# A change to a kernel

A Trainium2 kernel in raw Bass. Each change is traced through the code before it is run; then its result is given, and at the end why.

## The inputs

From the reference program:

~~~python
kernel_name = 'mk_rec_standalone_d1_rec_r8_39ea29'
_drawn_inputs = setup_inputs
def setup_inputs(seed: int=0):
    np.random.seed(seed)
    _w = jnp.asarray
    def _rec_inputs():
        import jax
        import jax.numpy as jnp
        _rk = jax.random.key(seed)
        r_features = jax.random.uniform(jax.random.fold_in(_rk, 1), (512, 2, 5128), jnp.float32, 0.0, 1)
        r_stm = 0.00782532 + 1.00527 * jax.random.normal(jax.random.fold_in(_rk, 2), (512, 2, 1), jnp.float32)
        return (r_features, r_stm)
    r_features, r_stm = _rec_inputs()
    def _L0_rec_setup():
        import jax, jax.numpy as jnp
        import numpy as np
        B, P, NUM_FEATURES, M = (512, 2, 5128, 512)
        key = jax.random.key(seed)
        ks = jax.random.split(key, 8)
        return {'features': jax.random.uniform(ks[0], (B, P, NUM_FEATURES), dtype=jnp.float32), 'stm': jax.random.normal(ks[1], (B, P, 1), dtype=jnp.float32), 'W_ft': jax.random.normal(ks[2], (M, NUM_FEATURES), dtype=jnp.float32) * 0.01, 'b_ft': jax.random.normal(ks[3], (M,), dtype=jnp.float32) * 0.01, 'W1': jax.random.normal(ks[4], (32, 2 * M), dtype=jnp.float32) * 0.05, 'b1': jax.random.normal(ks[5], (32,), dtype=jnp.float32) * 0.05, 'W2': jax.random.normal(ks[6], (1, 32), dtype=jnp.float32) * 0.1, 'b2': jax.random.normal(ks[7], (1,), dtype=jnp.float32) * 0.1}
    _L0_rec_all = _L0_rec_setup()
    _L0_rec_in = {k: v for k, v in _L0_rec_all.items() if k in ('W_ft', 'b_ft', 'W1', 'b1', 'W2', 'b2')}
    del _L0_rec_all
    return {'r_features': r_features, 'r_stm': r_stm, 'L0_rec_W_ft': _L0_rec_in['W_ft'], 'L0_rec_b_ft': _L0_rec_in['b_ft'], 'L0_rec_W1': _L0_rec_in['W1'], 'L0_rec_b1': _L0_rec_in['b1'], 'L0_rec_W2': _L0_rec_in['W2'], 'L0_rec_b2': _L0_rec_in['b2']}
def setup_inputs(seed=0):
    import zlib
    import numpy as np
    out = dict(_drawn_inputs(seed))
    spreads = {}
    factors = {'L0_rec_b_ft': 2.8}
    for name, (base, spread) in spreads.items():
        noise = np.random.default_rng([zlib.crc32(name.encode()), seed]).standard_normal(out[name].shape)
        drawn = base * np.exp(spread * noise) if base else spread * noise
        out[name] = jnp.asarray(drawn.astype(out[name].dtype))
    for name, factor in factors.items():
        out[name] = (out[name] * factor).astype(out[name].dtype)
    return out
~~~

## The kernel

This version passes the check below.

~~~python
import concourse.bass as bass
from concourse import mybir
from contextlib import ExitStack
def feature_mlp_kernel(
    nc: bass.Bass,
    wx: bass.AP,
    b_ft: bass.AP,
    stm: bass.AP,
    w1: bass.AP,
    b1: bass.AP,
    w2b2: bass.AP,
    out: bass.AP,
):
    fp32 = mybir.dt.float32
    fp32r = mybir.dt.float32r
    ALU = mybir.AluOpType
    ACT = mybir.ActivationFunctionType
    P = 128
    F, COLS = wx.shape
    M = b_ft.shape[0] * b_ft.shape[1]
    ROWS = stm.shape[1]
    BATCH = ROWS // 2
    N = 512
    MT = M // P
    HALVES = ROWS // N
    BANKS = MT * HALVES
    H2 = w1.shape[2]
    BT = BATCH // P
    TILES = F // P
    REST = F - TILES * P
    RING = 4
    GROUPS = TILES // RING
    REST_PARTS = 3
    QUAD = 32
    assert COLS == M + ROWS and TILES == GROUPS * RING and BATCH == N and REST <= QUAD
    ctx = ExitStack()
    with ctx:
        def sb(name, shape, dt=fp32):
            return ctx.enter_context(nc.sbuf_tensor(name, shape, dt))
        def sem(name):
            return ctx.enter_context(nc.semaphore(name))
        raw = sb("raw", [P, RING, COLS])
        high = sb("high", [P, RING, COLS], fp32r)
        low = sb("low", [P, RING, COLS], fp32r)
        rest_raw = sb("rest_raw", [REST_PARTS * QUAD, COLS])
        rest = sb("rest", [REST_PARTS * QUAD, COLS], fp32r)
        b_ft_sb = sb("b_ft_sb", [P, MT])
        stm_sb = sb("stm_sb", [P, ROWS])
        w1_sb = sb("w1_sb", [P, BANKS, H2])
        b1_sb = sb("b1_sb", [1, H2])
        ones = sb("ones", [1, P])
        w2b2_sb = sb("w2b2_sb", [P, 1, H2 + 1])
        scaled = sb("scaled", [P, BANKS, N])
        l1 = sb("l1", [P, BANKS, N])
        l2 = sb("l2", [P, BT, H2 + 1])
        weighted = sb("weighted", [P, BT, H2 + 1])
        y = sb("y", [P, BT])
        acc = [ctx.enter_context(nc.psum_tensor(f"acc{b}", [P, N], fp32)) for b in range(BANKS)]
        l2_acc = acc[0][:, 0:BT * H2]
        raw_loaded = [sem(f"raw_loaded{s}") for s in range(RING)]
        first_w_loaded = sem("first_w_loaded")
        rest_cleared = sem("rest_cleared")
        rest_loaded = sem("rest_loaded")
        rest_high_ready = sem("rest_high_ready")
        rest_ready = sem("rest_ready")
        high_ready = sem("high_ready")
        low_ready = sem("low_ready")
        tile_used = sem("tile_used")
        constants_loaded = sem("constants_loaded")
        ones_ready = sem("ones_ready")
        bank_done = sem("bank_done")
        scaled_ready = sem("scaled_ready")
        l1_ready = sem("l1_ready")
        l2_done = sem("l2_done")
        l2_ready = sem("l2_ready")
        weighted_ready = sem("weighted_ready")
        y_ready = sem("y_ready")
        stored = sem("stored")
        CONSTANTS = 5
        HEAD = M + N
        def parts_of(tile):
            return tile + 2
        def tile_rows(tile):
            return wx[bass.ds(tile * P, P), :]
        block = ctx.enter_context(nc.Block())
        @block.sync
        def _(sp):
            sp.dma_start(raw[:, 0, 0:HEAD], wx[0:P, 0:HEAD]).then_inc(first_w_loaded, 16)
            sp.dma_start(raw[:, 0, HEAD:COLS], wx[0:P, HEAD:COLS]).then_inc(raw_loaded[0], 16)
            sp.wait_ge(rest_cleared, 1)
            for part in range(REST_PARTS):
                sp.dma_start(rest_raw[part * QUAD:part * QUAD + REST, :], wx[TILES * P:F, :])\
                  .then_inc(rest_loaded, 16)
            for slot in range(1, RING):
                sp.dma_start(raw[:, slot, :], tile_rows(slot)).then_inc(raw_loaded[slot], 16)
            with sp.Fori(1, GROUPS) as g:
                for slot in range(RING):
                    sp.wait_ge(low_ready, g * RING + parts_of(slot - RING))
                    sp.dma_start(raw[:, slot, :], tile_rows(g * RING + slot)).then_inc(raw_loaded[slot], 16)
            sp.wait_ge(y_ready, 1)
            sp.dma_start(out.rearrange("(p t) o -> p (t o)", t=BT), y[:, :]).then_inc(stored, 16)
            sp.wait_ge(stored, 16)
        @block.gpsimd
        def _(pool):
            pool.memset(rest_raw[:, :], 0.0).then_inc(rest_cleared, 1)
            pool.dma_start(b_ft_sb[:, :], b_ft).then_inc(constants_loaded, 16)
            pool.dma_start(stm_sb[:, :], stm.to_broadcast([P, ROWS])).then_inc(constants_loaded, 16)
            pool.dma_start(w1_sb[:, :, :], w1).then_inc(constants_loaded, 16)
            pool.dma_start(b1_sb[:, :], b1).then_inc(constants_loaded, 16)
            pool.dma_start(w2b2_sb[:, 0, :], w2b2.to_broadcast([P, H2 + 1])).then_inc(constants_loaded, 16)
            pool.memset(ones[:, :], 1.0).then_inc(ones_ready, 1)
            pool.memset(l2[:, :, H2:H2 + 1], 1.0).then_inc(ones_ready, 1)
        @block.scalar
        def _(act):
            act.wait_ge(first_w_loaded, 16)
            act.activation(high[:, 0, 0:HEAD], raw[:, 0, 0:HEAD], ACT.Copy).then_inc(high_ready, 1)
            act.wait_ge(raw_loaded[0], 16)
            act.activation(high[:, 0, HEAD:COLS], raw[:, 0, HEAD:COLS], ACT.Copy).then_inc(high_ready, 1)
            act.wait_ge(rest_loaded, 16 * REST_PARTS)
            act.activation(rest[:, :], rest_raw[:, :], ACT.Copy).then_inc(rest_high_ready, 1)
            for slot in range(1, RING):
                act.wait_ge(raw_loaded[slot], 16)
                act.activation(high[:, slot, :], raw[:, slot, :], ACT.Copy).then_inc(high_ready, 1)
            with act.Fori(1, GROUPS) as g:
                for slot in range(RING):
                    act.wait_ge(raw_loaded[slot], g * 16 + 16)
                    act.wait_ge(tile_used, g * RING + slot - RING + 1)
                    act.activation(high[:, slot, :], raw[:, slot, :], ACT.Copy).then_inc(high_ready, 1)
        @block.vector
        def _(dve):
            def split_low(slot, a, b):
                return dve.tensor_tensor(low[:, slot, a:b], raw[:, slot, a:b],
                                         high[:, slot, a:b].bitcast(fp32), ALU.subtract)
            dve.wait_ge(high_ready, 1)
            split_low(0, 0, HEAD).then_inc(low_ready, 1)
            dve.wait_ge(high_ready, 2)
            split_low(0, HEAD, COLS).then_inc(low_ready, 1)
            dve.wait_ge(rest_high_ready, 1)
            for part, a, b in ((1, 0, M), (2, M, COLS)):
                rows = slice(part * QUAD, (part + 1) * QUAD)
                dve.tensor_tensor(rest[rows, a:b], rest_raw[rows, a:b],
                                  rest[rows, a:b].bitcast(fp32), ALU.subtract).then_inc(rest_ready, 1)
            for slot in range(1, RING):
                dve.wait_ge(high_ready, parts_of(slot))
                split_low(slot, 0, COLS).then_inc(low_ready, 1)
            with dve.Fori(1, GROUPS) as g:
                for slot in range(RING):
                    dve.wait_ge(high_ready, g * RING + parts_of(slot))
                    split_low(slot, 0, COLS).then_inc(low_ready, 1)
            dve.wait_ge(constants_loaded, 16 * CONSTANTS)
            for bank in range(BANKS):
                half, m = divmod(bank, MT)
                dve.wait_ge(bank_done, bank + 1)
                dve.scalar_tensor_tensor(scaled[:, bank, :], acc[bank][:, :], b_ft_sb[:, m:m + 1],
                                         stm_sb[:, half * N:(half + 1) * N], ALU.add, ALU.mult)\
                   .then_inc(scaled_ready, 1)
                dve.wait_ge(scaled_ready, bank + 1)
                dve.tensor_scalar(l1[:, bank, :], scaled[:, bank, :], 0.0, 1.0, ALU.max, ALU.min)\
                   .then_inc(l1_ready, 1)
            dve.wait_ge(l2_done, 1)
            dve.wait_ge(ones_ready, 2)
            dve.tensor_scalar(l2[:, :, 0:H2], l2_acc.rearrange("p (t n) -> p t n", t=BT), 0.0, 1.0,
                              ALU.max, ALU.min).then_inc(l2_ready, 1)
            dve.wait_ge(l2_ready, 1)
            dve.tensor_tensor(weighted[:, :, :], l2[:, :, :], w2b2_sb[:, :, :].to_broadcast([P, BT, H2 + 1]),
                              ALU.mult).then_inc(weighted_ready, 1)
            dve.wait_ge(weighted_ready, 1)
            dve.reduce_sum(y[:, :], weighted[:, :, :], axis=mybir.AxisListType.X).then_inc(y_ready, 1)
        @block.tensor
        def _(pe):
            def product(bank, w, x, start=False, stop=False):
                half, m = divmod(bank, MT)
                return pe.matmul(acc[bank][:, :], w[:, m * P:(m + 1) * P],
                                 x[:, M + half * N:M + (half + 1) * N], start=start, stop=stop)
            def three_products(slot, bank, start=False, stop=False):
                product(bank, high[:, slot, :], high[:, slot, :], start=start)
                product(bank, high[:, slot, :], low[:, slot, :])
                return product(bank, low[:, slot, :], high[:, slot, :], stop=stop)
            def block_of_m(slot, m):
                for x in (high, low):
                    for half in range(HALVES):
                        product(half * MT + m, high[:, slot, :], x[:, slot, :])
                for half in range(HALVES):
                    last = product(half * MT + m, low[:, slot, :], high[:, slot, :])
                return last
            def feature_tile(slot):
                for m in range(MT):
                    last = block_of_m(slot, m)
                last.then_inc(tile_used, 1)
            for half in range(HALVES):
                pe.wait_ge(high_ready, half + 1)
                for m in range(MT):
                    product(half * MT + m, high[:, 0, :], high[:, 0, :], start=True)
            for half in range(HALVES):
                pe.wait_ge(low_ready, half + 1)
                for m in range(MT):
                    product(half * MT + m, high[:, 0, :], low[:, 0, :])
                    last = product(half * MT + m, low[:, 0, :], high[:, 0, :])
            last.then_inc(tile_used, 1)
            pe.wait_ge(rest_ready, 2)
            for bank in range(BANKS):
                product(bank, rest[:, :], rest[:, :])
            for slot in range(1, RING):
                pe.wait_ge(low_ready, parts_of(slot))
                feature_tile(slot)
            with pe.Fori(1, GROUPS - 1) as g:
                for slot in range(RING):
                    pe.wait_ge(low_ready, g * RING + parts_of(slot))
                    feature_tile(slot)
            def second_layer(bank):
                pe.wait_ge(l1_ready, bank + 1)
                for t in range(BT):
                    last = pe.matmul(l2_acc[:, t * H2:(t + 1) * H2], l1[:, bank, t * P:(t + 1) * P],
                                     w1_sb[:, bank, :], start=False,
                                     stop=bank == BANKS - 1 and t == BT - 1)
                return last
            for bank in range(BANKS):
                for slot in range(RING):
                    pe.wait_ge(low_ready, (GROUPS - 1) * RING + parts_of(slot))
                    last = three_products(slot, bank, stop=slot == RING - 1)
                last.then_inc(bank_done, 1)
                if bank == 1:
                    pe.wait_ge(scaled_ready, 1)
                    pe.wait_ge(ones_ready, 2)
                    pe.wait_ge(constants_loaded, 16 * CONSTANTS)
                    pe.matmul(l2_acc.rearrange("p (t n) -> p t n", t=BT), ones[:, :],
                              b1_sb[:, :].rearrange("o (t n) -> o t n", t=1).to_broadcast([1, BT, H2]),
                              start=True, stop=False)
                if bank >= 1:
                    second_layer(bank - 1)
            second_layer(BANKS - 1).then_inc(l2_done, 1)
def kernel(r_features, r_stm, L0_rec_W_ft, L0_rec_b_ft, L0_rec_W1, L0_rec_b1, L0_rec_W2, L0_rec_b2):
    import numpy as np
    import concourse.bacc as bacc
    from concourse.bass_utils import run_bass_kernel_spmd
    x, s, w_ft, b_ft, w1, b1, w2, b2 = (np.asarray(a) for a in (
        r_features, r_stm, L0_rec_W_ft, L0_rec_b_ft, L0_rec_W1, L0_rec_b1, L0_rec_W2, L0_rec_b2))
    batch, sides, features = x.shape
    m = w_ft.shape[0]
    p = 128
    t = batch // p
    x_t = x.reshape(p, t, sides, features).transpose(3, 2, 1, 0).reshape(features, sides * batch)
    stm = s.reshape(p, t, sides).transpose(2, 1, 0).reshape(1, sides * batch)
    arrays = {
        "wx": np.concatenate([w_ft.T, x_t], axis=1),
        "b_ft": b_ft.reshape(m // p, p).T,
        "stm": stm,
        "w1": w1.reshape(w1.shape[0], sides * m // p, p).transpose(2, 1, 0),
        "b1": b1.reshape(1, -1),
        "w2b2": np.concatenate([w2, b2.reshape(1, 1)], axis=1),
    }
    arrays = {name: np.ascontiguousarray(a) for name, a in arrays.items()}
    nc = bacc.Bacc("TRN2", target_bir_lowering=False, num_devices=1)
    args = [nc.dram_tensor(name, a.shape, mybir.dt.from_np(a.dtype), kind="ExternalInput").ap()
            for name, a in arrays.items()]
    out = nc.dram_tensor("y_out", (batch, 1), mybir.dt.float32, kind="ExternalOutput").ap()
    feature_mlp_kernel(nc, *args, out)
    r = run_bass_kernel_spmd(nc, [arrays], core_ids=[0])
    return r.results[0]["y_out"]
~~~

## The check

Each version is built for the chip and then run in the instruction-level simulator with its race detector on. The run must end, and the outputs must be finite and agree with the reference within bounds. A version can fail by a data race, a semaphore race, a deadlock, NaN or inf, wrong values, a read of memory that it has not written, or a refusal by the build. The simulator fills memory that was never written with NaN and refuses most reads of bytes that still belong to an earlier tile.

## Change 1, to the kernel above

~~~diff
--- before.py
+++ after.py
@@ -13,6 +13,7 @@
 ):
     fp32 = mybir.dt.float32
     fp32r = mybir.dt.float32r
+    bf16 = mybir.dt.bfloat16
     ALU = mybir.AluOpType
     ACT = mybir.ActivationFunctionType
     P = 128
@@ -28,11 +29,16 @@
     BT = BATCH // P
     TILES = F // P
     REST = F - TILES * P
-    RING = 4
+    RING = 5
     GROUPS = TILES // RING
+    CLOSING = 4
     REST_PARTS = 3
     QUAD = 32
+    WARM_UPS = 8
+    W0 = N
+    X0 = (0, N + M)
     assert COLS == M + ROWS and TILES == GROUPS * RING and BATCH == N and REST <= QUAD
+    assert CLOSING < RING
     ctx = ExitStack()
     with ctx:
         def sb(name, shape, dt=fp32):
@@ -44,21 +50,30 @@
         low = sb("low", [P, RING, COLS], fp32r)
         rest_raw = sb("rest_raw", [REST_PARTS * QUAD, COLS])
         rest = sb("rest", [REST_PARTS * QUAD, COLS], fp32r)
+        warm = sb("warm", [P, N], bf16)
         b_ft_sb = sb("b_ft_sb", [P, MT])
         stm_sb = sb("stm_sb", [P, ROWS])
-        w1_sb = sb("w1_sb", [P, BANKS, H2])
-        b1_sb = sb("b1_sb", [1, H2])
+        w1_raw = sb("w1_raw", [P, BANKS, H2])
+        w1_split = sb("w1_split", [P, BANKS, 2, H2], fp32r)
+        b1_row = sb("b1_row", [1, 1, 2 * H2])
         ones = sb("ones", [1, P])
         w2b2_sb = sb("w2b2_sb", [P, 1, H2 + 1])
         scaled = sb("scaled", [P, BANKS, N])
-        l1 = sb("l1", [P, BANKS, N])
+        positive = sb("positive", [P, BANKS, N])
+        l1_high = sb("l1_high", [P, BANKS, N], fp32r)
+        l1_low = sb("l1_low", [P, BANKS, N], fp32r)
+        l2_sum = sb("l2_sum", [P, BT, H2])
         l2 = sb("l2", [P, BT, H2 + 1])
         weighted = sb("weighted", [P, BT, H2 + 1])
         y = sb("y", [P, BT])
         acc = [ctx.enter_context(nc.psum_tensor(f"acc{b}", [P, N], fp32)) for b in range(BANKS)]
-        l2_acc = acc[0][:, 0:BT * H2]
+        l2_acc = acc[0][:, 0:BT * 2 * H2].rearrange("p (t n) -> p t n", t=BT)
+        warm_ready = sem("warm_ready")
         raw_loaded = [sem(f"raw_loaded{s}") for s in range(RING)]
-        first_w_loaded = sem("first_w_loaded")
+        first_loaded = [sem(f"first_loaded{n}") for n in range(3)]
+        first_x_high = sem("first_x_high")
+        first_w_high = sem("first_w_high")
+        first_low = sem("first_low")
         rest_cleared = sem("rest_cleared")
         rest_loaded = sem("rest_loaded")
         rest_high_ready = sem("rest_high_ready")
@@ -67,35 +82,45 @@
         low_ready = sem("low_ready")
         tile_used = sem("tile_used")
         constants_loaded = sem("constants_loaded")
-        ones_ready = sem("ones_ready")
-        bank_done = sem("bank_done")
+        constants_set = sem("constants_set")
+        w1_high_ready = sem("w1_high_ready")
+        w1_ready = sem("w1_ready")
+        piece_done = sem("piece_done")
         scaled_ready = sem("scaled_ready")
+        positive_ready = sem("positive_ready")
+        l1_high_ready = sem("l1_high_ready")
         l1_ready = sem("l1_ready")
         l2_done = sem("l2_done")
+        l2_sum_ready = sem("l2_sum_ready")
         l2_ready = sem("l2_ready")
         weighted_ready = sem("weighted_ready")
         y_ready = sem("y_ready")
         stored = sem("stored")
         CONSTANTS = 5
-        HEAD = M + N
-        def parts_of(tile):
-            return tile + 2
+        CONSTANTS_SET = 3
+        PIECES = [(bank, 0, N) for bank in range(BANKS - 1)] + \
+                 [(BANKS - 1, c, N // 2) for c in (0, N // 2)]
         def tile_rows(tile):
             return wx[bass.ds(tile * P, P), :]
         block = ctx.enter_context(nc.Block())
         @block.sync
         def _(sp):
-            sp.dma_start(raw[:, 0, 0:HEAD], wx[0:P, 0:HEAD]).then_inc(first_w_loaded, 16)
-            sp.dma_start(raw[:, 0, HEAD:COLS], wx[0:P, HEAD:COLS]).then_inc(raw_loaded[0], 16)
+            for part, (a, b) in enumerate(((0, W0 + P), (W0 + P, X0[1]), (X0[1], COLS))):
+                sp.dma_start(raw[:, 0, a:b], wx[0:P, a:b]).then_inc(first_loaded[part], 16)
             sp.wait_ge(rest_cleared, 1)
             for part in range(REST_PARTS):
                 sp.dma_start(rest_raw[part * QUAD:part * QUAD + REST, :], wx[TILES * P:F, :])\
                   .then_inc(rest_loaded, 16)
             for slot in range(1, RING):
                 sp.dma_start(raw[:, slot, :], tile_rows(slot)).then_inc(raw_loaded[slot], 16)
-            with sp.Fori(1, GROUPS) as g:
+            sp.wait_ge(first_low, 3)
+            sp.dma_start(raw[:, 0, :], tile_rows(RING)).then_inc(raw_loaded[0], 16)
+            for slot in range(1, RING):
+                sp.wait_ge(low_ready, slot)
+                sp.dma_start(raw[:, slot, :], tile_rows(RING + slot)).then_inc(raw_loaded[slot], 16)
+            with sp.Fori(2, GROUPS) as g:
                 for slot in range(RING):
-                    sp.wait_ge(low_ready, g * RING + parts_of(slot - RING))
+                    sp.wait_ge(low_ready, (g - 1) * RING + slot)
                     sp.dma_start(raw[:, slot, :], tile_rows(g * RING + slot)).then_inc(raw_loaded[slot], 16)
             sp.wait_ge(y_ready, 1)
             sp.dma_start(out.rearrange("(p t) o -> p (t o)", t=BT), y[:, :]).then_inc(stored, 16)
@@ -103,64 +128,99 @@
         @block.gpsimd
         def _(pool):
             pool.memset(rest_raw[:, :], 0.0).then_inc(rest_cleared, 1)
+            pool.memset(ones[:, :], 1.0).then_inc(constants_set, 1)
+            pool.memset(b1_row[:, :, H2:2 * H2], 0.0).then_inc(constants_set, 1)
+            pool.memset(l2[:, :, H2:H2 + 1], 1.0).then_inc(constants_set, 1)
+            pool.wait_ge(low_ready, 2)
             pool.dma_start(b_ft_sb[:, :], b_ft).then_inc(constants_loaded, 16)
             pool.dma_start(stm_sb[:, :], stm.to_broadcast([P, ROWS])).then_inc(constants_loaded, 16)
-            pool.dma_start(w1_sb[:, :, :], w1).then_inc(constants_loaded, 16)
-            pool.dma_start(b1_sb[:, :], b1).then_inc(constants_loaded, 16)
+            pool.dma_start(w1_raw[:, :, :], w1).then_inc(constants_loaded, 16)
+            pool.dma_start(b1_row[:, 0, 0:H2], b1).then_inc(constants_loaded, 16)
             pool.dma_start(w2b2_sb[:, 0, :], w2b2.to_broadcast([P, H2 + 1])).then_inc(constants_loaded, 16)
-            pool.memset(ones[:, :], 1.0).then_inc(ones_ready, 1)
-            pool.memset(l2[:, :, H2:H2 + 1], 1.0).then_inc(ones_ready, 1)
         @block.scalar
         def _(act):
-            act.wait_ge(first_w_loaded, 16)
-            act.activation(high[:, 0, 0:HEAD], raw[:, 0, 0:HEAD], ACT.Copy).then_inc(high_ready, 1)
-            act.wait_ge(raw_loaded[0], 16)
-            act.activation(high[:, 0, HEAD:COLS], raw[:, 0, HEAD:COLS], ACT.Copy).then_inc(high_ready, 1)
+            def split_high(slot, a=0, b=COLS):
+                return act.activation(high[:, slot, a:b], raw[:, slot, a:b], ACT.Copy)
+            act.wait_ge(first_loaded[0], 16)
+            split_high(0, X0[0], X0[0] + N).then_inc(first_x_high, 1)
+            act.wait_ge(first_loaded[2], 16)
+            split_high(0, X0[1], X0[1] + N).then_inc(first_x_high, 1)
             act.wait_ge(rest_loaded, 16 * REST_PARTS)
             act.activation(rest[:, :], rest_raw[:, :], ACT.Copy).then_inc(rest_high_ready, 1)
             for slot in range(1, RING):
                 act.wait_ge(raw_loaded[slot], 16)
-                act.activation(high[:, slot, :], raw[:, slot, :], ACT.Copy).then_inc(high_ready, 1)
-            with act.Fori(1, GROUPS) as g:
+                split_high(slot).then_inc(high_ready, 1)
+            act.wait_ge(raw_loaded[0], 16)
+            act.wait_ge(tile_used, 1)
+            split_high(0).then_inc(high_ready, 1)
+            for slot in range(1, RING):
+                act.wait_ge(raw_loaded[slot], 32)
+                act.wait_ge(tile_used, slot + 1)
+                split_high(slot).then_inc(high_ready, 1)
+            with act.Fori(2, GROUPS) as g:
                 for slot in range(RING):
-                    act.wait_ge(raw_loaded[slot], g * 16 + 16)
-                    act.wait_ge(tile_used, g * RING + slot - RING + 1)
-                    act.activation(high[:, slot, :], raw[:, slot, :], ACT.Copy).then_inc(high_ready, 1)
+                    act.wait_ge(raw_loaded[slot], g * 16 + (16 if slot else 0))
+                    act.wait_ge(tile_used, (g - 1) * RING + slot + 1)
+                    split_high(slot).then_inc(high_ready, 1)
+            act.wait_ge(constants_loaded, 16 * CONSTANTS)
+            act.activation(w1_split[:, :, 0, :], w1_raw[:, :, :], ACT.Copy).then_inc(w1_high_ready, 1)
+            for n, (bank, a, width) in enumerate(PIECES):
+                act.wait_ge(scaled_ready, n + 1)
+                act.activation(positive[:, bank, a:a + width], scaled[:, bank, a:a + width], ACT.Relu)\
+                   .then_inc(positive_ready, 1)
         @block.vector
         def _(dve):
-            def split_low(slot, a, b):
+            def split_low(slot, a=0, b=COLS):
                 return dve.tensor_tensor(low[:, slot, a:b], raw[:, slot, a:b],
                                          high[:, slot, a:b].bitcast(fp32), ALU.subtract)
-            dve.wait_ge(high_ready, 1)
-            split_low(0, 0, HEAD).then_inc(low_ready, 1)
-            dve.wait_ge(high_ready, 2)
-            split_low(0, HEAD, COLS).then_inc(low_ready, 1)
+            dve.memset(warm[:, :], 0.0).then_inc(warm_ready, 1)
+            dve.wait_ge(first_loaded[0], 16)
+            dve.tensor_copy(high[:, 0, W0:W0 + P], raw[:, 0, W0:W0 + P]).then_inc(first_w_high, 1)
+            dve.wait_ge(first_loaded[1], 16)
+            dve.tensor_copy(high[:, 0, W0 + P:W0 + M], raw[:, 0, W0 + P:W0 + M]).then_inc(first_w_high, 1)
+            dve.wait_ge(first_x_high, 1)
+            split_low(0, X0[0], X0[0] + N).then_inc(first_low, 1)
+            dve.wait_ge(first_w_high, 2)
+            split_low(0, W0, W0 + M).then_inc(first_low, 1)
+            dve.wait_ge(first_x_high, 2)
+            split_low(0, X0[1], X0[1] + N).then_inc(first_low, 1)
             dve.wait_ge(rest_high_ready, 1)
-            for part, a, b in ((1, 0, M), (2, M, COLS)):
+            for part, a, b in ((1, W0, W0 + M), (2, X0[0], X0[0] + N), (2, X0[1], X0[1] + N)):
                 rows = slice(part * QUAD, (part + 1) * QUAD)
                 dve.tensor_tensor(rest[rows, a:b], rest_raw[rows, a:b],
                                   rest[rows, a:b].bitcast(fp32), ALU.subtract).then_inc(rest_ready, 1)
-            for slot in range(1, RING):
-                dve.wait_ge(high_ready, parts_of(slot))
-                split_low(slot, 0, COLS).then_inc(low_ready, 1)
+            for tile in range(1, RING):
+                dve.wait_ge(high_ready, tile)
+                split_low(tile).then_inc(low_ready, 1)
             with dve.Fori(1, GROUPS) as g:
                 for slot in range(RING):
-                    dve.wait_ge(high_ready, g * RING + parts_of(slot))
-                    split_low(slot, 0, COLS).then_inc(low_ready, 1)
+                    dve.wait_ge(high_ready, g * RING + slot)
+                    split_low(slot).then_inc(low_ready, 1)
             dve.wait_ge(constants_loaded, 16 * CONSTANTS)
-            for bank in range(BANKS):
+            dve.wait_ge(w1_high_ready, 1)
+            dve.tensor_tensor(w1_split[:, :, 1, :], w1_raw[:, :, :], w1_split[:, :, 0, :].bitcast(fp32),
+                              ALU.subtract).then_inc(w1_ready, 1)
+            for n, (bank, a, width) in enumerate(PIECES):
                 half, m = divmod(bank, MT)
-                dve.wait_ge(bank_done, bank + 1)
-                dve.scalar_tensor_tensor(scaled[:, bank, :], acc[bank][:, :], b_ft_sb[:, m:m + 1],
-                                         stm_sb[:, half * N:(half + 1) * N], ALU.add, ALU.mult)\
+                piece = slice(a, a + width)
+                dve.wait_ge(piece_done, n + 1)
+                dve.scalar_tensor_tensor(scaled[:, bank, piece], acc[bank][:, piece], b_ft_sb[:, m:m + 1],
+                                         stm_sb[:, half * N + a:half * N + a + width], ALU.add, ALU.mult)\
                    .then_inc(scaled_ready, 1)
-                dve.wait_ge(scaled_ready, bank + 1)
-                dve.tensor_scalar(l1[:, bank, :], scaled[:, bank, :], 0.0, 1.0, ALU.max, ALU.min)\
+                dve.wait_ge(scaled_ready, n + 1)
+                dve.tensor_scalar(l1_high[:, bank, piece], scaled[:, bank, piece], 0.0, 1.0, ALU.max, ALU.min)\
+                   .then_inc(l1_high_ready, 1)
+                dve.wait_ge(positive_ready, n + 1)
+                dve.wait_ge(l1_high_ready, n + 1)
+                dve.scalar_tensor_tensor(l1_low[:, bank, piece], positive[:, bank, piece], 1.0,
+                                         l1_high[:, bank, piece].bitcast(fp32), ALU.min, ALU.subtract)\
                    .then_inc(l1_ready, 1)
             dve.wait_ge(l2_done, 1)
-            dve.wait_ge(ones_ready, 2)
-            dve.tensor_scalar(l2[:, :, 0:H2], l2_acc.rearrange("p (t n) -> p t n", t=BT), 0.0, 1.0,
-                              ALU.max, ALU.min).then_inc(l2_ready, 1)
+            dve.reduce_sum(l2_sum[:, :, :], l2_acc.rearrange("p t (s n) -> p t n s", s=2),
+                           axis=mybir.AxisListType.X).then_inc(l2_sum_ready, 1)
+            dve.wait_ge(l2_sum_ready, 1)
+            dve.wait_ge(constants_set, CONSTANTS_SET)
+            dve.tensor_scalar(l2[:, :, 0:H2], l2_sum[:, :, :], 0.0, 1.0, ALU.max, ALU.min).then_inc(l2_ready, 1)
             dve.wait_ge(l2_ready, 1)
             dve.tensor_tensor(weighted[:, :, :], l2[:, :, :], w2b2_sb[:, :, :].to_broadcast([P, BT, H2 + 1]),
                               ALU.mult).then_inc(weighted_ready, 1)
@@ -168,67 +228,83 @@
             dve.reduce_sum(y[:, :], weighted[:, :, :], axis=mybir.AxisListType.X).then_inc(y_ready, 1)
         @block.tensor
         def _(pe):
-            def product(bank, w, x, start=False, stop=False):
+            def product(bank, w, x, a=0, width=N, start=False, stop=False, second=False):
                 half, m = divmod(bank, MT)
-                return pe.matmul(acc[bank][:, :], w[:, m * P:(m + 1) * P],
-                                 x[:, M + half * N:M + (half + 1) * N], start=start, stop=stop)
-            def three_products(slot, bank, start=False, stop=False):
-                product(bank, high[:, slot, :], high[:, slot, :], start=start)
-                product(bank, high[:, slot, :], low[:, slot, :])
-                return product(bank, low[:, slot, :], high[:, slot, :], stop=stop)
-            def block_of_m(slot, m):
-                for x in (high, low):
-                    for half in range(HALVES):
-                        product(half * MT + m, high[:, slot, :], x[:, slot, :])
-                for half in range(HALVES):
-                    last = product(half * MT + m, low[:, slot, :], high[:, slot, :])
-                return last
+                return pe.matmul(acc[bank][:, a:a + width], w[:, W0 + m * P:W0 + (m + 1) * P],
+                                 x[:, X0[half] + a:X0[half] + a + width], start=start, stop=stop,
+                                 skip_group_check=second)
             def feature_tile(slot):
                 for m in range(MT):
-                    last = block_of_m(slot, m)
-                last.then_inc(tile_used, 1)
-            for half in range(HALVES):
-                pe.wait_ge(high_ready, half + 1)
-                for m in range(MT):
-                    product(half * MT + m, high[:, 0, :], high[:, 0, :], start=True)
-            for half in range(HALVES):
-                pe.wait_ge(low_ready, half + 1)
-                for m in range(MT):
-                    product(half * MT + m, high[:, 0, :], low[:, 0, :])
-                    last = product(half * MT + m, low[:, 0, :], high[:, 0, :])
+                    for x in (high, low):
+                        for half in range(HALVES):
+                            product(half * MT + m, high[:, slot, :], x[:, slot, :])
+                    for half in range(HALVES):
+                        last = product(half * MT + m, low[:, slot, :], high[:, slot, :])
+                return last
+            pe.wait_ge(warm_ready, 1)
+            for _ in range(WARM_UPS):
+                pe.matmul(acc[BANKS - 1][:, :], warm[:, 0:P], warm[:, :], start=True, stop=True)
+            pe.wait_ge(first_x_high, 1)
+            for m in range(MT):
+                if m < 2:
+                    pe.wait_ge(first_w_high, m + 1)
+                product(m, high[:, 0, :], high[:, 0, :], start=True)
+            pe.wait_ge(first_low, 1)
+            for m in range(MT):
+                product(m, high[:, 0, :], low[:, 0, :])
+            pe.wait_ge(first_low, 2)
+            for m in range(MT):
+                product(m, low[:, 0, :], high[:, 0, :])
+            pe.wait_ge(first_x_high, 2)
+            for m in range(MT):
+                product(MT + m, high[:, 0, :], high[:, 0, :], start=True)
+                product(MT + m, low[:, 0, :], high[:, 0, :])
+            pe.wait_ge(first_low, 3)
+            for m in range(MT):
+                last = product(MT + m, high[:, 0, :], low[:, 0, :])
             last.then_inc(tile_used, 1)
-            pe.wait_ge(rest_ready, 2)
+            pe.wait_ge(rest_ready, 3)
             for bank in range(BANKS):
                 product(bank, rest[:, :], rest[:, :])
             for slot in range(1, RING):
-                pe.wait_ge(low_ready, parts_of(slot))
-                feature_tile(slot)
+                pe.wait_ge(low_ready, slot)
+                feature_tile(slot).then_inc(tile_used, 1)
             with pe.Fori(1, GROUPS - 1) as g:
                 for slot in range(RING):
-                    pe.wait_ge(low_ready, g * RING + parts_of(slot))
-                    feature_tile(slot)
-            def second_layer(bank):
-                pe.wait_ge(l1_ready, bank + 1)
-                for t in range(BT):
-                    last = pe.matmul(l2_acc[:, t * H2:(t + 1) * H2], l1[:, bank, t * P:(t + 1) * P],
-                                     w1_sb[:, bank, :], start=False,
-                                     stop=bank == BANKS - 1 and t == BT - 1)
+                    pe.wait_ge(low_ready, g * RING + slot)
+                    feature_tile(slot).then_inc(tile_used, 1)
+            for slot in range(RING - CLOSING):
+                pe.wait_ge(low_ready, (GROUPS - 1) * RING + slot)
+                feature_tile(slot).then_inc(tile_used, 1)
+            def second_layer(n):
+                bank, a, width = PIECES[n]
+                pe.wait_ge(l1_ready, n + 1)
+                for t in range(a // P, (a + width) // P):
+                    for l1 in (l1_high, l1_low):
+                        last = pe.matmul(l2_acc[:, t, :], l1[:, bank, t * P:(t + 1) * P],
+                                         w1_split[:, bank, :, :].rearrange("p s n -> p (s n)"), start=False,
+                                         stop=n == len(PIECES) - 1 and t == BT - 1 and l1 is l1_low)
                 return last
-            for bank in range(BANKS):
-                for slot in range(RING):
-                    pe.wait_ge(low_ready, (GROUPS - 1) * RING + parts_of(slot))
-                    last = three_products(slot, bank, stop=slot == RING - 1)
-                last.then_inc(bank_done, 1)
-                if bank == 1:
+            for n, (bank, a, width) in enumerate(PIECES):
+                for slot in range(RING - CLOSING, RING):
+                    if n == 0:
+                        pe.wait_ge(low_ready, (GROUPS - 1) * RING + slot)
+                    second = a > 0
+                    product(bank, high[:, slot, :], high[:, slot, :], a, width, second=second)
+                    product(bank, high[:, slot, :], low[:, slot, :], a, width, second=second)
+                    last = product(bank, low[:, slot, :], high[:, slot, :], a, width,
+                                   stop=slot == RING - 1, second=second)
+                last.then_inc(piece_done, 1)
+                if n == 1:
                     pe.wait_ge(scaled_ready, 1)
-                    pe.wait_ge(ones_ready, 2)
+                    pe.wait_ge(constants_set, CONSTANTS_SET)
                     pe.wait_ge(constants_loaded, 16 * CONSTANTS)
-                    pe.matmul(l2_acc.rearrange("p (t n) -> p t n", t=BT), ones[:, :],
-                              b1_sb[:, :].rearrange("o (t n) -> o t n", t=1).to_broadcast([1, BT, H2]),
+                    pe.matmul(l2_acc, ones[:, :], b1_row[:, :, :].to_broadcast([1, BT, 2 * H2]),
                               start=True, stop=False)
-                if bank >= 1:
-                    second_layer(bank - 1)
-            second_layer(BANKS - 1).then_inc(l2_done, 1)
+                    pe.wait_ge(w1_ready, 1)
+                if n >= 1:
+                    second_layer(n - 1)
+            second_layer(len(PIECES) - 1).then_inc(l2_done, 1)
 def kernel(r_features, r_stm, L0_rec_W_ft, L0_rec_b_ft, L0_rec_W1, L0_rec_b1, L0_rec_W2, L0_rec_b2):
     import numpy as np
     import concourse.bacc as bacc
@@ -242,7 +318,7 @@
     x_t = x.reshape(p, t, sides, features).transpose(3, 2, 1, 0).reshape(features, sides * batch)
     stm = s.reshape(p, t, sides).transpose(2, 1, 0).reshape(1, sides * batch)
     arrays = {
-        "wx": np.concatenate([w_ft.T, x_t], axis=1),
+        "wx": np.concatenate([x_t[:, :batch], w_ft.T, x_t[:, batch:]], axis=1),
         "b_ft": b_ft.reshape(m // p, p).T,
         "stm": stm,
         "w1": w1.reshape(w1.shape[0], sides * m // p, p).transpose(2, 1, 0),
~~~

### Trace

1. Hunks in order.
 - Constants: RING 4 to 5, GROUPS 8, CLOSING 4, W0 = 512, X0 = (0, 1024).
 - Buffers: `warm`, `w1_raw`, `w1_split`, `b1_row`, `positive`, `l1_high`, `l1_low`, `l2_sum`. `l2_acc` becomes [P,4,64] in bank 0.
 - Semaphores: `first_loaded`, `first_x_high`, `first_w_high`, `first_low`, `constants_set`, `w1_*`, `piece_done` and more. `PIECES` has 9 entries, with bank 7 cut into two halves.
 - sync: tile 0 in three DMAs, tiles 5 to 9 peeled, loop from 2.
 - gpsimd: memsets moved up, constants wait for `low_ready` 2.
 - scalar: tile 0 split by columns, loop from 2, w1 copy, Relu pieces.
 - vector: warm memset, tile 0 copies, w1 low part, pieces, two-part reduction.
 - tensor: warm-ups, reordered tile 0, closing pieces, split second layer.
 - host: `wx` is x half 0, w, x half 1.

2. Shapes. F = 5128, so TILES = 40, REST = 8, and 8 * 5 = 40 satisfies the assert. COLS = 1536. Per partition in bytes: ring buffers 3 * 30720 = 92160; rest pair 12288; warm 1024; b_ft and stm 4112; w1 buffers 3072; b1, ones and w2b2 900; four [8,512] buffers 65536; the tail 1584. The sum is 180676, well below about 212992. PSUM keeps eight tiles, one per bank.

3. Layout. The host places x half 0 at 0:512, w at 512:1024 and x half 1 at 1024:1536. `product` reads w from `W0 + m * P` and x from `X0[half] + a`, which agrees. The three DMAs cover 0:640, 640:1024 and 1024:1536.

4. Tile 0: does every read follow its write? ACT writes high x0 after `first_loaded[0]` and x1 after `first_loaded[2]`. DVE writes w columns 512:640 and 640:1024, disjoint from ACT's. `split_low` for x0 waits for `first_x_high` 1, for w `first_w_high` 2, for x1 `first_x_high` 2. PE uses m=0 after `first_w_high` 1 and m=1..3 after 2. Low x0, low w and low x1 follow `first_low` 1, 2 and 3. All three products reach each of the eight banks, and `start=True` comes first in each.

5. Warm-ups write zeros to bank 7, and tile 0 reopens that bank with `start=True`. `warm_ready` orders the memset. The values leave nothing behind.

6. Ring counts. Tile t >= 1 gives `high_ready` t and `low_ready` t; tile t gives `tile_used` t + 1.
 - SP: tile 5 waits for `first_low` 3, by which ACT and DVE have finished raw slot 0. Tiles 6..9 wait for `low_ready` 1..4. At g=2, slot 0 the wait is 5 (tile 5); at g=7, slot 4 it is 34 (tile 34).
 - ACT: tile 5 is the first increment of `raw_loaded[0]`, value 16. At g=2 slot 0 needs 32 and slot 1 needs 48, matching the second and third loads. At g=7: 112 and 128. `tile_used` at g=7, slot 4 is 35, produced by tile 34.
 - DVE: g=1, slot 0 waits for `high_ready` 5, and g=7, slot 4 for 39. Overwriting low is covered because ACT waited for `tile_used` first.
 - PE: the loop takes tiles 5..34, then tile 35, then closing tiles 36..39. No wait exceeds its producer, so no deadlock appears. Each slot's next DMA starts after the previous one was consumed, so two DMAs do not share a count.

7. Remainder. Three parts load after `rest_cleared`, with the full 48 awaited. DVE makes w low in part 1 and both x lows in part 2, three increments; `pe.wait_ge(rest_ready, 3)` matches. Unloaded rows were zeroed.

8. Constants. Five DMAs give 80, awaited in full. The b1 DMA writes 0:32 and the memset 32:64. `constants_set` reaches 3. ACT writes w1 high, DVE waits for `w1_high_ready`, and PE waits for `w1_ready` before `second_layer(0)`.

9. Activation. `l1_high` is the clip rounded to fp32r; `l1_low` is min(Relu, 1) minus it, after `positive_ready` and `l1_high_ready`. The second layer multiplies both by [w_high, w_low], giving 64 columns per t. The bias fills the first 32 and zeros the second. The reduction over s adds both halves. Values agree with the reference.

10. Bank 0 reuse. The bias matmul clears bank 0's bits with `start=True`; before it stands `pe.wait_ge(scaled_ready, 1)`, so DVE's read of acc[0] has ended. The later DVE read waits for `l2_done`. This one is ordered for the whole bank.

11. Bank 7, cut in two. Piece 7 is (7, 0, 256), piece 8 is (7, 256, 256). Its accumulation: piece 8 has no start, and bits from tile 0 remain set, so sums are right; `skip_group_check=second` permits writing after the stop. Is DVE's read of the first half ordered against PE's writes to the second?
 - PE at n=7 increments `piece_done` to 8, then runs `second_layer(6)`, whose only wait is `l1_ready` 7. It then issues the piece 8 products into acc[7][:, 256:512].
 - DVE, after its own piece 6 work that gave `l1_ready` 7, waits for `piece_done` 8 and reads `acc[bank][:, piece]`, columns 0:256 of bank 7.
 - PE's next wait on DVE progress is `l1_ready` 8 in `second_layer(7)`, which stands after the piece 8 matmuls. Nothing holds those writes until `scaled_ready` 8.

12. The columns are disjoint, yet both accesses cover bank 7 in all four quadrants. The Trainium skill's PSUM page states that a TensorE write against a VectorE read on one bank and quadrant collides even at disjoint columns, and that guarding must be by bank and quadrant. The eight small second-layer matmuls may give DVE time to finish its 256-column read, but that is timing and not order.

13. Remaining places. DVE's last bank 7 read waits for `piece_done` 9, after which PE writes only bank 0. Relu reads SBUF only. The output DMA waits for `y_ready`.

14. Ranking: ring, values and space all close. The single open fault is the unordered PE write against the DVE read in bank 7 during piece 8. The likely forecast is a PSUM bank conflict reported as a race; the remaining doubt is whether a detector finds it when the accesses touch disjoint columns and may not overlap in time.

Verdict before the run: it fails with a data race (chance of passing: 36 in 100).

### Result

The version failed with a data race.

~~~text
PsumBankConflict: PSUM bank conflict (core 0): PE WRITE(acc7) and the earlier DVE READ(acc7) both use PSUM bank 7, partitions 0-31, and nothing orders them: the earlier instruction is DVE instruction #71 and engine PE is only synchronized with DVE instructions through #70.
Prior Instruction I-353 : DVE TensorScalarPtr wait:S[piece_done]>=8 out=[dt.float32@scaled_set+3584:[[4096, 128], [1, 256]]] in=[dt.float32@acc7_set:[[512, 128], [1, 256]], dt.float32@b_ft_sb_set+3:[[4, 128], [1, 1]], dt.float32@stm_sb_set+512:[[1024, 128], [1, 256]]] op0=AluOpType.add reverse0=False op1=AluOpType.mult reverse1=False apply_transpose=False is_tensor_scalar_addr=False is_scalar_tensor_tensor=True is_tensor_tensor_scan=False negate_second_output=False  update:S[scaled_ready]++1
Current Instruction I-861 :  PE Matmult out=[dt.float32@acc7_set+256:[[512, 128], [1, 256]]] in=[dt.float32r@high_set+2816:[[7680, 128], [1, 256]], dt.float32r@high_set+2432:[[7680, 128], [1, 128]]] start_tensor_calc=False stop_tensor_calc=False tile_size=(128, 128) tile_position=(0, 0) 
~~~

## Trying a fix

Steps 11 and 12 found this: I-861 writes columns 256:512 of `acc7` for piece 8 while I-353, DVE #71, may still read 0:256, and PE is ordered only through #70. A wait for `scaled_ready` 8 before piece 8 supplies the order and keeps both halves.

~~~diff
--- before.py
+++ after.py
@@ -287,4 +287,6 @@
                 return last
             for n, (bank, a, width) in enumerate(PIECES):
+                if a > 0:
+                    pe.wait_ge(scaled_ready, n)
                 for slot in range(RING - CLOSING, RING):
                     if n == 0:
~~~

At n = 8 the new wait needs the increment that #71 itself carries. DVE can reach it, because `piece_done` 8 is sent before the wait, and increment 9 follows `piece_done` 9, so it cannot race. No bytes or flags change. The remaining risk is a fault in the unreached tail: the bank 7 group, the two-part reduction, or the output bounds. Nothing there looks wrong, so passing is likely. Chance of passing: 90 in 100.

The patched version passed the check.

The run confirms that the new wait removes the conflict and that bank 7, the two-part reduction and the output hold in the simulator; the patched version was not run on a chip. The patch cures the fault. It gives up the overlap of piece 8's products with DVE's read of piece 7, while DVE's later piece 7 steps may still run beside them. Raising piece 7's `piece_done` only after piece 8's products would also order the two accesses, with DVE's read last.

## Why change 1 failed

The PSUM page of the Trainium skill decides it: order is owed per bank and quadrant, not per column. Before the change `bank_done` rose only after a bank's last product, so DVE read no bank that PE still had to write for the first layer.

A chip would meet the fault too if the accesses overlap: it neither arbitrates nor stalls, raises `PSUM_COLLISION`, and mostly returns wrong data to the reader.

The trace in hindsight. The forecast before the run was right, by the right cause; steps 11 and 12 decided it.

Step 6 is false in "tile t gives `tile_used` t + 1": tiles 36 to 39 give none, and the count ends at 36 with tile 35. No wait needs more than 35. The byte sum 180676 recounts correctly.

Step 11's statement that `skip_group_check=second` permits the write after the stop rested on a guess; the patched version, which keeps that argument, passed. The failing result settles step 14's doubt: the detector reports disjoint columns of one bank.

To carry over. When a change lets two of TensorE, VectorE and ScalarE use parts of one PSUM bank, look for a wait that orders their accesses, in either direction, wherever they share a quadrant. Disjoint columns do not replace it; order by bank and quadrant.
